# A change to a kernel

A Trainium2 kernel in raw Bass. Each change is traced through the code before it is run; then its result is given, and at the end why.

## The inputs

From the reference program:

~~~python
kernel_name = 'mk_metaformer_d4_conv_nchw96_r4_1760fa'
~~~

The reference program's inputs, by name, type and shape:

~~~text
x: float32 [16, 24, 56, 56]
L0_conv_w_qkv: float32 [24, 288]
L0_conv_pos_emb: float32 [169, 3]
L0_conv_w_out: float32 [96, 24]
L0_conv_b_out: float32 [24]
L0_ffn_W1: float32 [96, 24]
L0_ffn_b1: float32 [96]
L0_ffn_W2: float32 [24, 96]
L0_ffn_b2: float32 [24]
L1_conv_in_proj_w: float32 [96, 24]
L1_conv_conv2d_w: float32 [48, 1, 3, 3]
L1_conv_m_in_proj_w: float32 [96, 48]
L1_conv_m_conv1d_w: float32 [48, 1, 3]
L1_conv_m_conv1d_b: float32 [48]
L1_conv_m_x_proj_w: float32 [35, 48]
L1_conv_m_dt_proj_w: float32 [48, 3]
L1_conv_m_dt_proj_b: float32 [48]
L1_conv_m_A_log: float32 [48, 16]
L1_conv_m_D: float32 [48]
L1_conv_m_out_proj_w: float32 [48, 48]
L1_conv_out_proj_w: float32 [24, 48]
L1_ffn_W1: float32 [96, 24]
L1_ffn_b1: float32 [96]
L1_ffn_W2: float32 [24, 96]
L1_ffn_b2: float32 [24]
L2_conv_xw: float32 [64, 24]
L2_conv_xb: float32 [64]
L2_conv_bcw: float32 [128, 24]
L2_conv_bcb: float32 [128]
L2_conv_dw: float32 [64, 24]
L2_conv_db: float32 [64]
L2_conv_yw: float32 [64, 64]
L2_conv_yb: float32 [64]
L2_conv_mw: float32 [64, 256]
L2_conv_mb: float32 [64]
L2_conv_gw: float32 [64, 256]
L2_conv_gb: float32 [64]
L2_conv_ow: float32 [24, 64]
L2_conv_ob: float32 [24]
L2_ffn_W1: float32 [96, 24]
L2_ffn_b1: float32 [96]
L2_ffn_W2: float32 [24, 96]
L2_ffn_b2: float32 [24]
L3_conv_W_is: float32 [96, 24, 1, 3]
L3_conv_b_is: float32 [96]
L3_conv_W_ss: float32 [96, 24, 3]
L3_conv_b_ss: float32 [96]
L3_ffn_W1: float32 [96, 24]
L3_ffn_b1: float32 [96]
L3_ffn_W2: float32 [24, 96]
L3_ffn_b2: float32 [24]
~~~

## The kernel

This version passes the check below. Parts that the changes do not touch are left out, as marked.

~~~python
from contextlib import ExitStack
import numpy as np
import concourse.bass as bass
from concourse import mybir
F32 = mybir.dt.float32
BF16 = mybir.dt.bfloat16
F16 = mybir.dt.float16
E5M2 = mybir.dt.float8e5
U8 = mybir.dt.uint8
ALU = mybir.AluOpType
ACT = mybir.ActivationFunctionType
AX = mybir.AxisListType
P = 128
IMAGES = 16
# ... lines 15 to 21 left out
K = PIXELS // N
# ... lines 23 to 28 left out
def reached(eng, sem, value):
    if isinstance(value, int) and value <= 0:
        return
    eng.wait_ge(sem, value)
# ... lines 33 to 61 left out
def feed_forward_phase(nc, x, mixed_dram, normed_dram, out_dram, w, st, layer):
    with ExitStack() as ctx:
# ... lines 64 to 120 left out
        def has_next(s):
            return not isinstance(s, int) or s + 1 < CHUNKS
        def dram_rows(dram, j, g, start, length):
            return dram[j + g * J, :, bass.ds(start, length)]
        with nc.Block() as block:
# ... lines 126 to 273 left out
            def _(act):
# ... lines 275 to 297 left out
                def slot(s, turn, u, on):
# ... lines 299 to 306 left out
                    if not has_ff and on[3] and (not isinstance(s, int) or s < CHUNKS):
# ... lines 308 to 320 left out
            def _(pe):
# ... lines 322 to 356 left out
                def norm_only(s, u):
                    if not isinstance(s, int) or s < CHUNKS:
# ... lines 359 to 406 left out
def attention_phase(nc, w, x, normed, mixed):
    with ExitStack() as ctx:
        buf = Buffers(nc, ctx, "att")
        chunks = IMAGES * K
# ... lines 411 to 448 left out
        def slots(eng, slot):
            slot(0, 0, 0, (True, False, False))
            slot(1, 1, 0, (True, True, False))
            with eng.Fori(0, chunks // 2 - 1) as t:
                for p in range(2):
                    slot(t * 2 + (2 + p), p, t + 1, (True, True, True))
            slot(chunks, 0, chunks // 2, (False, True, True))
            slot(chunks + 1, 1, chunks // 2, (False, False, True))
        with nc.Block() as block:
            @block.sync
            def _(sp):
# ... lines 460 to 475 left out
                for p in range(2):
                    sp.wait_ge(left[p], 16 * chunks // 2)
            @block.gpsimd
            def _(pool):
# ... lines 480 to 500 left out
                with pool.Fori(0, chunks // 2 - 1) as t:
# ... lines 502 to 505 left out
                normalize(chunks - 2, 0)
                normalize(chunks - 1, 1)
# ... lines 508 to 613 left out
            def _(dve):
# ... lines 615 to 632 left out
                def subtract_maximum(c, p):
# ... lines 634 to 638 left out
                    dve.tensor_tensor(
                        prob[p][:, :, 0:T].rearrange("i (b g) j -> i b g j", b=2), s,
                        top[p][:].unsqueeze(3).to_broadcast([P, 2, 6, T]), ALU.subtract
# ... lines 642 to 670 left out
D = 2 * C
STATES = 16
DT_RANK = 3
DG = P // STATES
GROUPS = D // DG
TAPS_A = 5
TAPS_B = 4
Z0 = 64
M2 = Z0 + D
SMALL = 2.0 ** -6
RING = 4
BEHIND = 6
def mamba_phase(nc, w, x, normed, mixed):
    with ExitStack() as ctx:
        buf = Buffers(nc, ctx, "mam")
        chunks = IMAGES * K
# ... lines 687 to 696 left out
        sel_f = buf.sbuf("sel_f", [M2, 2, GROUPS, P])
        sel_both = buf.sbuf("sel_both", [M2, 2, GROUPS, P], BF16)
        sel_one = buf.sbuf("sel_one", [M2, 2, GROUPS, P], BF16)
        sel_bc = buf.sbuf("sel_bc", [M2, 2, P])
        sel_y = buf.sbuf("sel_y", [P, GROUPS, D])
        a_neg = buf.sbuf("a_neg", [P, GROUPS])
        a_log = buf.sbuf("a_log", [P, GROUPS])
# ... lines 704 to 706 left out
        keep = buf.sbuf("keep", [P, chunks])
# ... lines 708 to 713 left out
        xg = [buf.sbuf(f"xg{p}", [M2 + 1, 2 + N]) for p in range(RING)]
        half_tanh2 = buf.sbuf("half_tanh2", [M2, N])
        xz = [buf.sbuf(f"xz{p}", [M2 + 1, N]) for p in range(RING)]
# ... lines 717 to 727 left out
        rest = [buf.sbuf(f"rest{p}", [M2, N]) for p in range(2)]
        dt_parts = [buf.sbuf(f"dt_parts{p}", [M2, N], BF16) for p in range(2)]
        u_parts = [buf.sbuf(f"u_parts{p}", [M2, N], BF16) for p in range(2)]
        last_parts = [buf.sbuf(f"last_parts{p}", [M2, N], BF16) for p in range(2)]
# ... lines 732 to 735 left out
        h = [buf.sbuf(f"h{p}", [P, GROUPS, N]) for p in range(2)]
        h0 = buf.sbuf("start_state", [P, 2, GROUPS])
# ... lines 738 to 752 left out
        (projected, tanhed, activated, projected2, tanhed2, activated2, projected3, mags, exps,
         logs, terms, sers, sers_a, marked, picked, dts, us, bcs, repeated, reps_sb, dt_rep,
         u_rep, decays, rounded, dt_rests, u_rests, dt_split, u_split, inputs_, starts, scanned,
         weighed, gathered, skipped, zed, mixed_out, gated, finished, resulted) = (buf.sem(n) for n in (
             "projected", "tanhed", "activated", "projected2", "tanhed2", "activated2",
             "projected3", "mags", "exps", "logs", "terms", "sers", "sers_a", "marked", "picked",
             "dts", "us", "bcs", "repeated", "reps_sb", "dt_rep", "u_rep", "decays", "rounded",
             "dt_rests", "u_rests", "dt_split", "u_split", "inputs", "starts", "scanned",
             "weighed", "gathered", "skipped", "zed", "mixed_out", "gated", "finished",
             "resulted"))
        n_loads = 17
        def slots(eng, slot):
            def active(s):
                return [0 <= s - k < chunks for k in range(5)]
            for s in range(RING):
                slot(s, s, 0, active(s))
            with eng.Fori(0, chunks // RING - 1) as t:
                for u in range(RING):
                    slot(t * RING + (RING + u), u, t * (RING // 2) + RING // 2, active(RING))
            for u in range(RING):
                slot(chunks + u, u, chunks // 2, active(chunks + u))
        with nc.Block() as block:
            @block.sync
            def _(sp):
# ... lines 777 to 805 left out
                for c in range(chunks - BEHIND, chunks):
                    store(c, c % 2)
                sp.wait_ge(weights_in, n_loads * 16)
                for p in range(2):
                    sp.wait_ge(left[p], 16 * chunks // 2)
            @block.tensor
            def _(pe):
# ... lines 813 to 837 left out
                def repeat_bc(c, p):
                    pe.wait_ge(bcs, c + 1)
                    pe.wait_ge(activated, min(c + 3, chunks) if isinstance(c, int) else c + 3)
                    pe.wait_ge(activated2, min(c + 2, chunks) if isinstance(c, int) else c + 2)
# ... lines 842 to 844 left out
                def repeat(c, p, g):
                    m = c * GROUPS + g
                    if g == 0:
                        pe.wait_ge(dt_split, c + 1)
                        pe.wait_ge(u_split, c + 1)
                    reached(pe, scanned, m - 1)
                    for i, (ps, parts, sem) in enumerate(((ps_dt, dt_parts, dt_rep),
                                                          (ps_u, u_parts, u_rep))):
                        pe.matmul(ps[g % 2][:, 0:N], sel_both[:, i, g, :], parts[p][:],
                                  start=True, stop=False)
                        pe.matmul(ps[g % 2][:, 0:N], sel_one[:, i, g, :], last_parts[p][:],
                                  start=False, stop=True).then_inc(sem, 1)
                def gather(c, g):
                    m = c * GROUPS + g
                    pe.wait_ge(weighed, m + 1)
                    if g == 0:
                        reached(pe, skipped, c)
                    pe.matmul(ps_y[0:D, 0:N], sel_y[:, g, :], hc[g % 2][:], start=(g == 0),
                              stop=(g == GROUPS - 1)).then_inc(gathered, 1)
                def out_inner(c):
                    pe.wait_ge(zed, c + 1)
                    reached(pe, resulted, c)
                    pe.matmul(ps_y[Z0:M2, 0:N], w_mo[:], y_z[:], start=True,
                              stop=True).then_inc(mixed_out, 1)
                def out_outer(c):
                    pe.wait_ge(gated, c + 1)
                    pe.matmul(ps_y[Z0:Z0 + C, 0:N], w_out[:], y_gate[:], start=True,
                              stop=True).then_inc(finished, 1)
                def slot(s, u, pairs, on):
# ... lines 874 to 882 left out
                    if on[1]:
                        project2(s - 1, (u - 1) % RING)
# ... lines 885 to 898 left out
                    if on[1]:
                        project3(s - 1, (u - 1) % RING)
# ... lines 901 to 906 left out
            def _(act):
# ... lines 908 to 920 left out
                def small_exp(c):
# ... lines 922 to 924 left out
                    reached(act, picked, c)
# ... lines 926 to 937 left out
                def first_parts(c, p):
                    act.wait_ge(dts, c + 1)
                    act.activation(dt_parts[p][0:D, :], steps[p][0:D, :], ACT.Copy
                                   ).then_inc(rounded, 1)
                    act.wait_ge(us, c + 1)
                    act.activation(u_parts[p][Z0:M2, :], steps[p][Z0:M2, :], ACT.Copy
                                   ).then_inc(rounded, 1)
                def second_parts(c, p):
                    act.wait_ge(dt_rests, c + 1)
                    act.activation(dt_parts[p][Z0:M2, :], rest[p][Z0:M2, :], ACT.Copy
                                   ).then_inc(rounded, 1)
                    act.wait_ge(u_rests, c + 1)
                    act.activation(u_parts[p][0:D, :], rest[p][0:D, :], ACT.Copy
                                   ).then_inc(rounded, 1)
                def keep_reps(c, p):
                    act.wait_ge(repeated, c + 1)
                    reached(act, inputs_, (c - 1) * GROUPS)
                    reached(act, weighed, (c - 1) * GROUPS)
                    act.activation(b_rep[p][:], ps_g[:, 0:N], ACT.Copy)
                    act.activation(c_rep[p][:], ps_z[:, 0:N], ACT.Copy).then_inc(reps_sb, 1)
                def decay(c, g):
                    act.wait_ge(dt_rep, c * GROUPS + (g + 1))
                    act.activation(ps_dt[g % 2][:, 0:N], ps_dt[g % 2][:, 0:N], ACT.Exp,
                                   scale=a_neg[:, g:g + 1]).then_inc(decays, 1)
                def take_result(c, p, n_left):
                    act.wait_ge(finished, c + 1)
                    reached(act, left[p], n_left * 16)
                    act.activation(result[p][:], ps_y[Z0:Z0 + C, 0:N], ACT.Copy
# ... lines 966 to 968 left out
                    if on[3]:
                        keep_reps(c, (u - 3) % 2)
                        decay(c, 0)
                        decay(c, 1)
                    if on[2]:
                        log(s - 2)
                    if on[1]:
                        tanh_inner(s - 1)
                    if on[3]:
                        decay(c, 2)
                    if on[2]:
                        first_parts(s - 2, u % 2)
                    if on[0]:
                        tanh_outer(s)
                    if on[3]:
                        decay(c, 3)
                    if on[2]:
                        second_parts(s - 2, u % 2)
                    if on[3]:
                        decay(c, 4)
                        decay(c, 5)
                    if on[1]:
                        small_exp(s - 1)
                    if on[4]:
                        take_result(s - 4, u % 2, pairs + (u // 2 - 2))
                    if on[1]:
                        series_terms(s - 1)
                slots(act, slot)
            @block.vector
            def _(dve):
                n_chain = [0]
                def linked(ins):
                    n_chain[0] += 1
                    ins.then_inc(chained, 1)
                    dve.wait_ge(chained, n_chain[0])
                for tile in xg + xz:
                    linked(dve.memset(tile[96:M2 + 1], 1.0))
                    dve.memset(tile[0:M2], 0.0)
                for tile, value in ((one, 1.0), (minus_half, -0.5), (y_z, 0.0), (y_gate, 0.0),
                                    (h[0], 0.0), (h[1], 0.0),
                                    (bc[0], 0.0), (bc[1], 0.0), *((t, 0.0) for t in dt_parts),
                                    *((t, 0.0) for t in u_parts),
                                    *((t, 0.0) for t in last_parts)):
                    dve.memset(tile[:], value)
                dve.wait_ge(weights_in, n_loads * 16)
                dve.wait_ge(exp_a, 1)
                linked(dve.tensor_scalar(a_neg[:], a_neg[:], -1.0, None, ALU.mult))
                linked(dve.tensor_tensor(win_a[:], win_a[:], tap_a[:], ALU.mult))
                linked(dve.tensor_tensor(win_b[:], win_b[:], tap_b[:], ALU.mult))
                linked(dve.scalar_tensor_tensor(win2[:], win2[:], 0.5, tap1[:], ALU.mult,
                                                ALU.mult))
                linked(dve.tensor_scalar(wx[0:D], wx[0:D], 0.5, None, ALU.mult))
                dve.wait_ge(folded, 1)
                linked(dve.tensor_scalar(wx[0:D, 0:D], ps_g[0:D, 0:D], 0.5, None, ALU.mult))
                linked(dve.tensor_copy(sel_both[:, 0], sel_f[:, 0]))
                linked(dve.tensor_scalar(sel_both[:, 1], sel_f[:, 0], 0.5, None, ALU.mult))
                linked(dve.tensor_copy(sel_one[:, 0], sel_f[:, 1]))
                linked(dve.tensor_tensor(sel_one[:, 1], sel_both[:, 0], sel_one[:, 0],
                                         ALU.subtract))
                linked(dve.tensor_scalar(sel_one[:, 1], sel_one[:, 1], 0.5, None, ALU.mult))
                linked(dve.tensor_scalar(skip_w[:], skip_w[:], 0.5, None, ALU.mult))
                linked(dve.tensor_scalar(w_mo[:], w_mo[:], 0.5, None, ALU.mult))
                linked(dve.tensor_scalar(w_out[:], w_out[:], 0.5, None, ALU.mult))
                dve.memset(h0[:], 0.0).then_inc(prepared, 1)
                def carry(c, r):
                    reached(dve, activated, c)
                    reached(dve, gated, c - 3)
                    dve.tensor_scalar(xg[r][0:D, 0:2], xg[(r - 1) % RING][0:D, N:N + 2],
                                      keep[0:D, bass.ds(c, 1)], None, ALU.mult)
                def activate(c, r):
                    dve.wait_ge(tanhed, c + 1)
                    dve.scalar_tensor_tensor(xg[r][0:M2, 2:2 + N], half_tanh[:], 1.0,
                                             ps_g[0:M2, 0:N], ALU.add, ALU.mult
                                             ).then_inc(activated, 1)
                def activate2(c, r):
                    dve.wait_ge(tanhed2, c + 1)
                    dve.scalar_tensor_tensor(xz[r][0:M2], half_tanh2[:], 1.0,
                                             ps_z[0:M2, 0:N], ALU.add, ALU.mult
                                             ).then_inc(activated2, 1)
                def take_bc(c, p):
# ... lines 1049 to 1067 stand in the diff
                def start(c, p):
                    reached(dve, scanned, c * GROUPS)
                    dve.tensor_scalar(h0[:, p, :], h[1 - p][:, :, N - 1],
                                      keep[:, bass.ds(c, 1)], None, ALU.mult).then_inc(starts, 1)
                def drive(c, p, g):
                    m = c * GROUPS + g
                    dve.wait_ge(u_rep, m + 1)
                    if g == 0:
                        dve.wait_ge(reps_sb, c + 1)
                    dve.tensor_tensor(dbx[g % 2][:], ps_u[g % 2][:, 0:N], b_rep[p][:], ALU.mult
                                      ).then_inc(inputs_, 1)
                def scan(c, p, g):
                    m = c * GROUPS + g
                    dve.wait_ge(inputs_, m + 1)
                    dve.wait_ge(decays, m + 1)
                    if g == 0:
                        dve.wait_ge(starts, c + 1)
                        reached(dve, weighed, (c - 1) * GROUPS)
                    dve.tensor_tensor_scan(h[p][:, g, :], ps_dt[g % 2][:, 0:N], dbx[g % 2][:],
                                           h0[:, p, g:g + 1], ALU.mult, ALU.add
                                           ).then_inc(scanned, 1)
                def dt_rest(c, p):
                    dve.wait_ge(rounded, c * 4 + 1)
                    dve.tensor_tensor(rest[p][Z0:M2, :], steps[p][0:D, :], dt_parts[p][0:D, :],
                                      ALU.subtract).then_inc(dt_rests, 1)
                def dt_last(c, p):
                    dve.wait_ge(rounded, c * 4 + 3)
                    dve.tensor_tensor(last_parts[p][0:D, :], rest[p][Z0:M2, :],
                                      dt_parts[p][Z0:M2, :], ALU.subtract).then_inc(dt_split, 1)
                def u_rest(c, p):
                    dve.wait_ge(rounded, c * 4 + 2)
                    dve.tensor_tensor(rest[p][0:D, :], steps[p][Z0:M2, :], u_parts[p][Z0:M2, :],
                                      ALU.subtract).then_inc(u_rests, 1)
                def u_last(c, p):
                    dve.wait_ge(rounded, c * 4 + 4)
                    dve.tensor_tensor(last_parts[p][Z0:M2, :], rest[p][0:D, :],
                                       u_parts[p][0:D, :], ALU.subtract).then_inc(u_split, 1)
                def skip(c, r):
                    dve.wait_ge(gathered, (c + 1) * GROUPS)
                    dve.scalar_tensor_tensor(y_skip[Z0:M2, :], xz[r][0:D, :], skip_w[:, 0:1],
                                             ps_y[0:D, 0:N], ALU.mult, ALU.add
                                             ).then_inc(skipped, 1)
                def gate_out(c, r):
                    dve.wait_ge(mixed_out, c + 1)
                    dve.tensor_tensor(y_gate[Z0:M2, :], ps_y[Z0:M2, 0:N],
# ... lines 1113 to 1149 stand in the diff
                def series(c):
                    pool.wait_ge(terms, c + 1)
                    reached(pool, picked, c)
                    pool.tensor_tensor(ser1[:], third[:], quarter[:], ALU.subtract
                                       ).then_inc(sers_a, 1)
                    pool.wait_ge(sers_a, c * 2 + 1)
                    pool.tensor_tensor(ser2[:], ser1[:], sq[:], ALU.mult).then_inc(sers_a, 1)
                    pool.wait_ge(sers_a, c * 2 + 2)
                    pool.tensor_tensor(ser3[:], ser2[:], ex[:], ALU.add).then_inc(sers, 1)
                def weigh(c, p, g):
                    m = c * GROUPS + g
                    pool.wait_ge(scanned, m + 1)
                    reached(pool, gathered, m - 1)
                    if g == 0:
                        pool.wait_ge(reps_sb, c + 1)
                    if g == 2:
                        reached(pool, zed, c)
                    pool.tensor_tensor(hc[g % 2][:], h[p][:, g, :], c_rep[p][:], ALU.mult
                                       ).then_inc(weighed, 1)
                def times_z(c, r):
                    after = (c + 1) * GROUPS + 2
                    pool.wait_ge(weighed, min(after, chunks * GROUPS) if isinstance(c, int)
                                 else after)
                    pool.wait_ge(skipped, c + 1)
                    pool.tensor_tensor(y_z[Z0:M2, :], y_skip[Z0:M2, :], xz[r][Z0:M2, :],
                                       ALU.mult).then_inc(zed, 1)
                def slot(s, u, pairs, on):
                    c, q = s - 3, (u - 3) % 2
                    if on[2]:
                        series(s - 2)
                    if on[3]:
                        weigh(c, q, 0)
                        weigh(c, q, 1)
                    if on[4]:
                        times_z(s - 4, u)
                    if on[3]:
                        for g in range(2, GROUPS):
                            weigh(c, q, g)
                slots(pool, slot)
LAT = 64
DIRS = 4
BY_ROW, FORWARD = (0, 2), (0, 1)
ORDER = (0, 2, 1, 3)
def four_scan_phase(nc, w, x, normed, mixed):
    with ExitStack() as ctx:
        buf = Buffers(nc, ctx, "scan")
        pairs = IMAGES // 2
        w_in = buf.sbuf("w_in", [P, 4, P])
        biases = buf.sbuf("biases", [P, 4])
        minus_db = buf.sbuf("minus_db", [P, 1])
        yw = buf.sbuf("yw", [LAT, LAT])
        merge_t = buf.sbuf("merge_t", [LAT, 2, DIRS, LAT])
        yb = buf.sbuf("yb", [LAT, 1])
        merge_b = buf.sbuf("merge_b", [P, 2])
        w_merge = buf.sbuf("w_merge", [P, 2, DIRS, P])
        w_out = buf.sbuf("w_out", [P, LAT])
        b_out = buf.sbuf("b_out", [LAT, 1])
        keep = buf.sbuf("keep", [P, K])
        small = buf.sbuf("small", [P, 16])
        xin = [buf.sbuf(f"xin{p}", [P, ROWS, PAD]) for p in range(2)]
        us = [buf.sbuf(f"us{p}", [P, N]) for p in range(2)]
        rest = [buf.sbuf(f"rest{p}", [P, N]) for p in range(2)]
        ub = [buf.sbuf(f"ub{p}", [P, N]) for p in range(2)]
        decay = buf.sbuf("decay", [P, 2 * PIXELS])
        drive = buf.sbuf("drive", [P, 2 * PIXELS])
        cs = buf.sbuf("cs", [P, 2 * PIXELS])
        turned_in = [buf.sbuf(f"turned_in{p}", [P, DIRS - 1, 2, N]) for p in range(2)]
        h = [buf.sbuf(f"h{p}", [P, DIRS, N]) for p in range(2)]
        start = [buf.sbuf(f"start{p}", [P, DIRS]) for p in range(2)]
        ch = [buf.sbuf(f"ch{p}", [P, DIRS, N]) for p in range(2)]
        gate = [buf.sbuf(f"gate{p}", [P, N]) for p in range(2)]
        prod = [buf.sbuf(f"prod{p}", [P, N]) for p in range(2)]
        result = [buf.sbuf(f"result{p}", [LAT, N]) for p in range(2)]
        ps_in = [buf.psum(f"ps_in{i}", [P, BANK]) for i in range(4)]
        ps_merged = buf.psum("ps_merged", [P, BANK])
        ps_gate = buf.psum("ps_gate", [P, BANK])
        ps_out = buf.psum("ps_out", [P, BANK])
        weights_in, prepared, folded = (buf.sem(n) for n in ("weights_in", "prepared", "folded"))
        loaded = [buf.sem(f"loaded{p}") for p in range(2)]
        left = [buf.sem(f"left{p}") for p in range(2)]
        (projected, sided, multiplied, fronted, turned, started, scanned, weighed, merged, sigmoided,
         gated, outed, resulted) = (buf.sem(n) for n in (
             "projected", "sided", "multiplied", "fronted", "turned", "started", "scanned",
             "weighed", "merged", "sigmoided", "gated", "outed", "resulted"))
        U, DELTA, B_, C_ = range(4)
        counters = ((projected, 4), (sided, 4), (multiplied, 1), (fronted, 1), (turned, 6),
                    (scanned, DIRS), (weighed, DIRS), (merged, 1), (gated, 1), (outed, 1))
        def done(c, per_chunk=1):
            return (c + 3) * per_chunk
        def stages(eng, slot, tail):
            def stage(f, b, half):
                peeled = b is not None and isinstance(b, int) and b == 0
                if peeled:
                    for p in range(2):
                        slot(f, b, half, 0, p, p == 1)
                with eng.Fori(0, K // 2 - int(peeled)) as t:
                    for p in range(2):
                        slot(f, b, half, t + int(peeled), p, b is not None)
            stage(0, None, 0)
            stage(1, 0, 1)
            if pairs > 2:
                with eng.Fori(0, pairs // 2 - 1) as i:
                    stage(i * 2 + 2, i * 2 + 1, 0)
                    stage(i * 2 + 3, i * 2 + 2, 1)
            stage(None, pairs - 1, 0)
            tail(pairs * K - 1, 1)
        def ring(tile, half):
            return tile[:, half * PIXELS:(half + 1) * PIXELS]
        def in_order(tile, half, d, t, p):
            image = ring(tile, half)
            k = t * 2 + p if d in FORWARD else t * -2 + (K - 1 - p)
            if d in BY_ROW:
                return image[:, bass.ds(k * N, N)]
            return image.rearrange("p (y x) -> p x y", x=SIDE)[:, bass.ds(k * ROWS, ROWS), :]
        with nc.Block() as block:
            @block.sync
            def _(sp):
                for tile, name in ((w_in, "ss_w_in"), (biases, "ss_biases"), (yw, "ss_yw"),
                                   (merge_t, "ss_merge_t"), (yb, "ss_yb"),
                                   (merge_b, "ss_merge_b"), (w_out, "ss_w_out"),
# ... lines 1270 to 1287 left out
            def _(pe):
# ... lines 1289 to 1304 left out
                def slot(f, b, half, t, p, has_tail):
# ... lines 1306 to 1319 left out
                    for n in range(DIRS):
                        pe.wait_ge(weighed, done(c - 1, DIRS) + (n + 1))
# ... lines 1322 to 1327 left out
            def _(act):
# ... lines 1329 to 1347 left out
                def slot(f, b, half, t, p, has_tail):
# ... lines 1349 to 1363 left out
                    if f is not None:
                        c = f * K + (t * 2 + p)
                        at = bass.ds((t * 2 + p) * N, N)
                        if not isinstance(f, int) or f > 1:
                            act.wait_ge(weighed, done((f - 1) * K - 1, DIRS))
# ... lines 1369 to 1377 left out
                        act.activation(rest[p][:], ps_in[DELTA][:, 0:N], ACT.Sigmoid,
# ... lines 1379 to 1384 left out
            def _(dve):
# ... lines 1386 to 1410 left out
                def slot(f, b, half, t, p, has_tail):
                    if b is not None:
# ... lines 1413 to 1421 left out
                        dve.wait_ge(weighed, done(c - 2, DIRS))
# ... lines 1423 to 1436 left out
                    if f is not None:
# ... lines 1438 to 1444 left out
                        dve.tensor_tensor(ring(drive, half)[:, bass.ds((t * 2 + p) * N, N)],
                                          ub[p][:], rest[p][:], ALU.mult).then_inc(fronted, 1)
                stages(dve, slot, tail)
            @block.gpsimd
            def _(pool):
                def slot(f, b, half, t, p, has_tail):
# ... lines 1451 to 1454 left out
                    for n, d in enumerate(ORDER):
# ... lines 1456 to 1462 left out
                        pool.tensor_tensor(out, hd, in_order(cs, 1 - half, d, t, p), ALU.mult
                                           ).then_inc(weighed, 1)
# ... lines 1465 to 1467 left out
def row_lstm_phase(nc, w, x, normed, mixed):
    with ExitStack() as ctx:
# ... lines 1470 to 1492 left out
        with nc.Block() as block:
# ... lines 1494 to 1514 left out
            def _(pe):
                pe.wait_ge(zeroed, 3)
                pe.wait_ge(weights_in, 16 * (2 + IMAGES + G))
                def from_input(y, p):
                    if not isinstance(y, int):
# ... lines 1520 to 1623 left out
def mamba_layout(a, w):
# ... lines 1625 to 1631 left out
    win[4, :, Z0:M2] = inp[D:].T
# ... lines 1633 to 1642 left out
    win2[0:D, 2, Z0:M2] = inner[D:].T
# ... lines 1644 to 1649 left out
    wx[0:D, Z0:Z0 + STATES] = xp[DT_RANK:DT_RANK + STATES].T
    wx[0:D, Z0 + 32:Z0 + 32 + STATES] = xp[DT_RANK + STATES:].T
# ... lines 1652 to 1654 left out
    sel = np.zeros((D, GROUPS, P), f)
    for g in range(GROUPS):
        sel[DG * g + lane // STATES, g, lane] = 1
    halves = np.zeros((M2, 2, GROUPS, P), f)
    halves[0:D] = sel[:, None]
    halves[Z0:M2, 0] = sel
# ... lines 1661 to 1663 left out
    bc[Z0 + lane % STATES, 0, lane] = 1
    bc[Z0 + 32 + lane % STATES, 1, lane] = 1
    w["mb_sel_bc"] = bc
    w["mb_a_log"] = a["L1_conv_m_A_log"].reshape(GROUPS, P).T
    w["mb_skip"] = a["L1_conv_m_D"].reshape(D, 1)
    w_mo, w_out = np.zeros((M2, D), f), np.zeros((M2, C), f)
    w_mo[Z0:] = a["L1_conv_m_out_proj_w"].T
    w_out[Z0:] = a["L1_conv_out_proj_w"].T
# ... lines 1672 to 1733 left out
~~~

## The check

Each version is built for the chip and then run in the instruction-level simulator with its race detector on. The run must end, and the outputs must be finite and agree with the reference within bounds. A version can fail by a data race, a semaphore race, a deadlock, NaN or inf, wrong values, a read of memory that it has not written, or a refusal by the build. The simulator fills memory that was never written with NaN and refuses most reads of bytes that still belong to an earlier tile.

## Change 1, to the kernel above

~~~diff
--- before.py
+++ after.py
@@ -1049,19 +1049,23 @@
                     dve.wait_ge(projected3, c + 1)
                     reached(dve, repeated, c - 1)
                     dve.tensor_copy(bc[p][Z0:M2, :], ps_d[Z0:M2, 0:N]).then_inc(bcs, 1)
+                def mark_small(c):
                     dve.wait_ge(exps, c + 1)
+                    reached(dve, picked, c)
                     dve.tensor_scalar(is_small[:], ex[:], SMALL, None, ALU.is_lt
                                       ).then_inc(marked, 1)
-                def step_size(c, p, r):
+                def pick_log(c):
                     dve.wait_ge(marked, c + 1)
                     dve.wait_ge(logs, c + 1)
                     dve.wait_ge(sers, c + 1)
                     dve.memset(gate[:], 0.0)
                     dve.copy_predicated(log1[:], is_small[:], ser3[:]).then_inc(picked, 1)
+                def step_size(c, p):
                     dve.wait_ge(picked, c + 1)
                     reached(dve, u_rep, (c - 1) * GROUPS)
                     dve.scalar_tensor_tensor(steps[p][0:D, :], ps_d[0:D, 0:N], 0.0, log1[:],
                                              ALU.max, ALU.add).then_inc(dts, 1)
+                def step_input(c, p, r):
                     dve.wait_ge(dts, c + 1)
                     dve.tensor_tensor(steps[p][Z0:M2, :], steps[p][0:D, :], xz[r][0:D, :], ALU.mult
                                       ).then_inc(us, 1)
@@ -1113,37 +1117,52 @@
                                       xg[r][Z0:M2, 2:2 + N], ALU.mult).then_inc(gated, 1)
                 def slot(s, u, pairs, on):
                     c, q = s - 3, (u - 3) % 2
-                    def group(g):
+                    def drive_group(g):
                         if on[3]:
                             drive(c, q, g)
+                    def scan_group(g):
+                        if on[3]:
                             scan(c, q, g)
+                    drive_group(0)
                     if on[2]:
                         take_bc(s - 2, u % 2)
+                        mark_small(s - 2)
                     if on[3]:
                         start(c, q)
-                    group(0)
-                    group(1)
+                    scan_group(0)
+                    drive_group(1)
                     if on[4]:
                         skip(s - 4, u)
+                    scan_group(1)
                     if on[2]:
-                        step_size(s - 2, u % 2, (u - 2) % RING)
-                    group(2)
+                        pick_log(s - 2)
+                    drive_group(2)
+                    if on[2]:
+                        step_size(s - 2, u % 2)
+                    scan_group(2)
+                    if on[2]:
+                        step_input(s - 2, u % 2, (u - 2) % RING)
                     if on[1]:
                         activate2(s - 1, (u - 1) % RING)
                     if on[2]:
                         dt_rest(s - 2, u % 2)
+                    drive_group(3)
+                    if on[2]:
                         u_rest(s - 2, u % 2)
-                    group(3)
+                    scan_group(3)
                     if on[2]:
                         dt_last(s - 2, u % 2)
-                        u_last(s - 2, u % 2)
-                    if on[4]:
-                        gate_out(s - 4, u)
-                    group(4)
                     if on[0]:
                         carry(s, u)
                         activate(s, u)
-                    group(5)
+                    drive_group(4)
+                    if on[2]:
+                        u_last(s - 2, u % 2)
+                    scan_group(4)
+                    drive_group(5)
+                    if on[4]:
+                        gate_out(s - 4, u)
+                    scan_group(5)
                 slots(dve, slot)
             @block.gpsimd
             def _(pool):
~~~

### Trace

1. The diff, in order.
 - Old `step_size` and the tail of `take_bc` are divided. `mark_small` waits `exps`, gains `reached(dve, picked, c)` and writes `is_small`. `pick_log` waits `marked`, `logs` and `sers`, clears `gate` and writes `log1`.
 - `step_size` keeps the `dts` half and loses its `r` argument. `step_input` waits `dts` and writes the upper rows of `steps[p]`, incrementing `us`.
 - In the vector `slot`, `group(g)` becomes `drive_group(g)` (`dbx[g % 2]`, `ps_u`) and `scan_group(g)` (`h[p]`, `ps_dt`).
 - `drive_group(0)` moves ahead of `take_bc`. `skip`, the step-size pieces, `dt_rest` and `u_rest` are interleaved between drives and scans.
 - `carry`/`activate` now follow `dt_last`, before group 4's drive. `u_last` moves after `drive_group(4)`, and `gate_out(s - 4, u)` moves after `drive_group(5)`.

2. Is `is_small` safe under the new split? `mark_small(c)` overwrites it after `picked >= c`, which is the count after `copy_predicated` of chunk c-1. For c=0 the value is 0, so `reached` returns without a wait, and nothing has read the buffer earlier. For c=1 it waits for 1. `pick_log(c)` waits `marked >= c+1`, so write before read is ordered too.

3. Are `log1` and `steps` still ordered? `step_size` waits `picked >= c+1` before it reads `log1`, and `u_rep >= (c-1)*GROUPS` before it overwrites `steps[p]`, as before. `step_input` waits `dts >= c+1` and reads `steps[p][0:D]` and `xz[r][0:D]`. The call passes `(u - 2) % RING`, the same ring index as before. `activate2(s - 1)` writes index `(u - 1) % RING`, a different buffer.

4. Does an early drive overwrite `dbx`? GROUPS is D // DG: `DT_RANK = 3`, STATES=16 and DG=8 are printed, and ACT names decay(c, 0) through decay(c, 5), so GROUPS is 6. Take m=2, which rewrites `dbx[0]` last read by scan m=0. `drive` waits `u_rep >= 3`. PE increments that only after `reached(pe, scanned, m - 1)`, meaning scanned >= 1, so scan 0 has completed. At m=1 of chunk 1 (global m=7), PE required scanned >= 6, so scan 5, the last reader of `dbx[1]`, is done. Middle and last trips have the same difference of two. This one closes through PE's wait.

5. Can `drive_group(0)`, now first, wait for something later in its own slot? It needs `u_rep` for chunk s-3, group 0, and `reps_sb >= s-2`. `u_rep` rests on `dt_split` and `u_split` for chunk s-3, produced in slot s-1. `reps_sb` rests on `repeat_bc(s-3)`: bcs >= s-2 (slot s-1), activated >= s (activate of chunk s-1, slot s-1), activated2 >= s-1 (chunk s-2, slot s-1). All belong to an earlier slot. The intervening PE slot lines are left out, so PE's own placement is not confirmed.

6. Can the ACT queue and the DVE queue block each other? ACT runs decay 0, 1, log, decay 2, `first_parts`, `tanh_outer`, decay 3, `second_parts`, decay 4, 5. `first_parts` needs `dts` and `us`. `step_input` sits after scan 2, which needs only decay 2, already ahead of `first_parts`. `second_parts` needs `dt_rests` and `u_rests`, both before scan 3. `dt_last` needs rounded c*4+3, and `u_last` c*4+4, both from `second_parts`, whose inputs are already issued. `activate(s)` needs `tanhed`, whose `tanh_outer(s)` comes ahead of decay 3. No cycle is formed by these.

7. Does Pool agree with the new place of `skip`? `times_z(s-4)` needs weighed up to group 1 of chunk s-3, plus `skipped`. DVE issues `skip` before scan 1. `skip` needs all six gathers of chunk s-4, fed by weighs of the earlier slot. `skip` does not need scan 1, so this closes.

8. Does moving `gate_out` behind `carry` matter? The ring `xg` has four buffers, and both calls use index u. `gate_out(s - 4, u)` reads `xg[r][Z0:M2, 2:2 + N]`, and `activate(s, u)` writes `xg[r][0:M2, 2:2 + N]`. The protection is in `carry`:
 `reached(dve, gated, c - 3)`.
 `gate_out` of chunk j brings `gated` to j+1 through `.then_inc(gated, 1)`. Chunk s-4 gives s-3, exactly what `carry(s)` demands.

9. Run the slots. At s=0, 1, 2, 3 the thresholds are -3, -2, -1, 0, so `reached` returns at once; `active(s)` has on[4] false, so no `gate_out` is issued and `gated` stays 0.
 First loop trip, t=0, u=0: `s = t * RING + (RING + u)` is 4. `active(RING)` gives five trues. The threshold is the expression t*4+1. It is not a plain int, so `eng.wait_ge(sem, value)` is emitted and evaluates to 1.
 In the new order DVE reaches `carry(4, 0)` after `dt_last`, with `gated` at 0. The only `gate_out(0, 0)` stands after `drive_group(4)`, `u_last`, `scan_group(4)` and `drive_group(5)` on that same DVE stream. DVE waits on its own later instruction.

10. Could anything else raise `gated`? The printed increment is the one in `gate_out`. PE's `out_outer` only waits on it and increments `finished`. The Trainium skill describes ScalarE/VectorE queues as strict FIFO, so the later `gate_out` cannot pass the blocked `carry`. A middle slot s=8 would need 5 with only chunks 0 to 3 gated before it, and the last front slot s=chunks-1 needs chunks-4 in the same way. The wait would fail on every steady slot; slot 4 is simply first.

11. Could a race precede slot 4? In slots 0 to 3 the moved reads are covered: `is_small` by `picked`, `dbx` by `u_rep`, `rest` by the `rounded` counts, and `h0` by `starts`. `rest[p][0:D]`, written by `u_rest`, is read by `u_last` after `rounded >= c*4+4`, which ACT reaches only after `u_rests`. No earlier unordered pair appears in the printed lines.

12. Weighing: the `gated` wait is unsatisfiable on every schedule, met in the first loop trip. The tail and the other engines then starve: ACT's next `tanh` work and PE's projections wait for `activated`. The forecast is a hang on DVE at `carry(4, 0)`, with `gated` at 0 against 1.

Verdict before the run: it deadlocks (chance of passing: 2 in 100).

### Result

The version deadlocked.

~~~text
DeadlockException: Deadlock detected!
simulate(): machine quiescent with 13 timeline(s) still parked — deadlock:
  Core 0: DVE waits for an instruction of its own.
  The program has branches, so an instruction said to be still to come may never run.
  Core 0: DVE is stuck at I-12328 (FusedRegOps, just before kernel.py:1036): mam_gated (Sem199) is 0 and must be >= 1. DVE I-4064 (TensorTensor, kernel.py:1116) would add 1, but comes 12 instructions after this wait, on the same engine; 7 more instructions would add to it.
  Core 0: PL is stuck at I-4631 (EventSemaphore, just before kernel.py:1186): mam_scanned (Sem193) is 10 and must be >= 11. DVE I-3985 (TensorScalarPtr, kernel.py:1090) adds 1 on each pass of its loop, and DVE is stuck in that loop at I-12328; 41 more instructions would add to it.
  Core 0: SP is stuck at I-2467 (DMACopy, kernel.py:795): mam_resulted (Sem201) is 0 and must be >= 1. ACT I-3484 (Activation, kernel.py:965) would add 1, but comes 1 instruction after I-12320, where ACT is stuck; 7 more instructions would add to it.
  Core 0: ACT is stuck at I-12320 (FusedRegOps, just before kernel.py:965): mam_finished (Sem200) is 0 and must be >= 1. PE I-2865 (Matmult, kernel.py:871) would add 1, but PE is stuck at it; 7 more instructions would add to it.
  Core 0: PE is stuck at I-2865 (Matmult, kernel.py:871): mam_gated (Sem199) is 0 and must be >= 1. DVE I-4064 (TensorTensor, kernel.py:1116) would add 1, but comes 12 in
~~~

## Trying a fix

Step 9 found it: DVE I-12328, the wait in `carry(4, 0)` before line 1036, sees `mam_gated` at 0 against 1, while I-4064 at line 1116, `gate_out(0, 0)`, comes 12 instructions later. The cure is `gate_out(s - 4, u)` ahead of `carry(s, u)`.

~~~diff
--- before.py
+++ after.py
@@ -1153,4 +1153,6 @@
                     if on[2]:
                         dt_last(s - 2, u % 2)
+                    if on[4]:
+                        gate_out(s - 4, u)
                     if on[0]:
                         carry(s, u)
@@ -1161,6 +1163,4 @@
                     scan_group(4)
                     drive_group(5)
-                    if on[4]:
-                        gate_out(s - 4, u)
                     scan_group(5)
                 slots(dve, slot)
~~~

`gated` now reaches s-3 before `carry(s, u)` asks for it, and `xg` keeps its guard. The new risk is `mixed_out`, wanted before `u_last` and group 4. Its inputs need `weighed` at 8 in slot 4, and Pool already waits for `scanned` 11. PE stands at `out_outer`, likely past `out_inner`. Every other order of the change stays, and only a race hidden in later slots weighs against a pass. Chance of passing: 88 in 100.

The patched version passed the check.

The run confirms that `mixed_out` reaches DVE before `u_last` and group 4, which rested on a guess at left-out PE lines ("likely past `out_inner`"). No later fault showed; the patched version was not run on a chip. The patch cures the fault and keeps the guard on `xg`. It gives up only the late place of `gate_out` behind `drive_group(5)`. Moving `carry` and `activate` behind that call would also put the increment before the wait, but that order was not run, and some PE lines that could wait for `activated` are left out.

## Why change 1 failed

The rule comes from the code: `carry` holds `reached(dve, gated, c - 3)`, and only `gate_out` increments `gated`, on the same Vector stream. The original kernel had the same wait but called `gate_out` before `group(4)`, with `carry` after it.

The Trainium skill's PSUM page calls the VectorE queue strict FIFO, so a chip would hang as well; not run.

The trace in hindsight. The forecast of the hang was right. Steps 8 and 9 decided it, and both hold.

Step 12 is false in "ACT's next `tanh` work and PE's projections wait for `activated`". The message has ACT waiting for `finished` at 1 and PE for `gated` at 1. The cause that the step names is unaffected.

Step 5 left PE's own slot order open, since those lines are not printed. In the first run scans reached 10, so `drive_group(0)` got through in slots 3 and 4. The patched version keeps that call first and ran to the end, so the later slots close too.

Step 11 looked for races only before slot 4. The pass of the patched version reports none in any slot, with the other moves of the change still in place.

To carry over. When calls inside a software-pipelined slot are reordered on one engine, compare each wait threshold with the increment issued by that same engine, at the first slot where both are active. Where the threshold is the count that the same slot's own increment brings, as `c - 3` in `carry(s)` is for `gate_out(s - 4)`, the increment must come first in the slot.
